# A change to a kernel

A Trainium2 kernel in raw Bass. Each change is traced through the code before it is run; then its result is given, and at the end why.

## The kernel

This version passes the check below.

~~~python
from contextlib import ExitStack
import concourse.bass as bass
from concourse import mybir
P = 128
F32 = mybir.dt.float32
F32R = mybir.dt.float32r
I32 = mybir.dt.int32
ALU = mybir.AluOpType
ACT = mybir.ActivationFunctionType
ONE_HOT = (4, 13, 18, 19, 21, 22, 23, 5, 6, 8)
ROWS = 125
def feature_order(feats):
    return [f for f in range(feats) if f not in ONE_HOT] + list(ONE_HOT)
def chunking(feats):
    half = (feats - 1) // 2
    per_chunk = -(-feats // 3)
    return half, per_chunk
def w1_rows(feats, dense):
    half, per_chunk = chunking(feats)
    order = feature_order(feats)
    pairs = feats * (feats - 1) // 2
    rows = []
    for i in range(feats):
        rows.append(pairs + i if i < dense else -2 if i == dense else -1)
        for k in range(1, half + 1):
            a, b = sorted((order[i], order[(i + k) % feats]))
            rows.append(b * (b - 1) // 2 + a)
    return rows
def dlrm_tower(nc, dense, idx_rows, ids_hot, tables, w1, w2, b2, w3, y):
    T, FEATS = idx_rows.shape[1:]
    D = tables[0].shape[1]
    DENSE = dense.shape[2]
    KR, KC, H1 = w1.shape
    C2 = w3.shape[1]
    H2 = C2 * P
    C1 = H1 // P
    TILE = P
    HALF, PER_CHUNK = chunking(FEATS)
    assert D == P and FEATS == 2 * HALF + 1 and KC * PER_CHUNK == FEATS and KR == PER_CHUNK * (HALF + 1)
    GATHERED = [f for f in range(FEATS) if f not in ONE_HOT]
    GF = len(GATHERED)
    O = len(ONE_HOT)
    QUAD = 4
    QUADS = -(-GF // QUAD)
    EB = 2
    HT = 2
    HALVES = T // HT
    HN = HT * TILE
    TB = 2 * HT
    PITCH = 28
    CH = [tables[f].shape[0] // ROWS for f in ONE_HOT]
    KINDS = sorted(set(CH))
    AT = [sum(CH[:o]) for o in range(O + 1)]
    GROUP = 2
    GROUPS = [c // GROUP for c in CH]
    SLOTS = 6
    LOOK = 1
    IDS = 7
    BANKS = 3
    J = 4
    GROUPS32 = TILE // J
    PER_BANK = GROUPS32 // 2
    WRAP = HALF
    FROWS = FEATS + WRAP
    YB = 2
    assert all(tables[f].shape[0] == ROWS * c and c % GROUP == 0 for f, c in zip(ONE_HOT, CH))
    assert SLOTS >= LOOK * max(GROUPS)
    SPLIT = 112
    RAW = max(CH) * D
    RAWS = HT * TILE * PITCH // RAW
    def quad(q):
        return range(q * QUAD, min(GF, (q + 1) * QUAD))
    def plan(t):
        h, odd = divmod(t, HT)
        last = t == T - 1
        hots = []
        if h + 1 < HALVES:
            first = O * 2 // 5
            hots = [("hot", h + 1, o) for o in (range(first, O) if odd else range(first))]
        parts = 2 if last else 4 if odd else 3
        dots = []
        if t > 0:
            cuts = [GROUPS32 * i // parts for i in range(parts + 1)]
            dots = [("dots", t - 1, a, b) for a, b in zip(cuts, cuts[1:])]
        rest = [(kind, t - 2) for kind in ("flat", "layer1", "layer2", "layer3")] if t > 1 else []
        held = 0 if odd else QUADS - 2
        out = []
        for q in range(QUADS):
            if t > 0:
                out.append(("quad", t, q))
            out += dots[q:q + 1]
            if last and q == 1:
                out += rest[1:]
            elif last and q == 2:
                out += [("ring", t - 1), ("flat", t - 1)]
            elif last and q == 3:
                out += [(kind, t - 1) for kind in ("layer1", "layer2", "layer3")]
            elif not last or q == 0:
                out += rest[q:q + 1]
            if q >= held:
                a, b = q - held, QUADS - held
                out += hots[len(hots) * a // b:len(hots) * (a + 1) // b]
        if t > 0 and not last:
            out.append(("ring", t - 1))
        return out
    HOT0 = [("hot", 0, o) for o in range(O)]
    START = []
    for q in range(QUADS):
        START += HOT0[O * q // QUADS:O * (q + 1) // QUADS] + [("quad", 0, q)]
    END = [("dots", T - 1, 0, GROUPS32), ("ring", T - 1)]
    END += [(kind, T - 1) for kind in ("flat", "layer1", "layer2", "layer3")]
    ORDER = START + [step for t in range(T) for step in plan(t)] + END
    USE = {step: u for u, step in enumerate(step for step in ORDER if step[0] in ("quad", "hot"))}
    TURNED = {step: i + 1 for i, step in enumerate(s for s in USE if s[0] == "quad")}
    HOTS = [step for step in USE if step[0] == "hot"]
    BEFORE = [0]
    for _, _, o in HOTS:
        BEFORE.append(BEFORE[-1] + GROUPS[o])
    READ = {step: n for n, step in enumerate(HOTS)}
    ctx = ExitStack()
    with ctx:
        def sb(name, shape, dt=F32):
            return ctx.enter_context(nc.sbuf_tensor(name, shape, dt))
        def ps(name, shape):
            return ctx.enter_context(nc.psum_tensor(name, shape, F32))
        def sem(name):
            return ctx.enter_context(nc.semaphore(name))
        idx = sb("idx", [P, T, FEATS], I32)
        dense_sb = sb("dense_sb", [P, T, DENSE])
        emb = sb("emb", [P, EB, GF, D])
        tbl = sb("tbl", [P, 2, AT[O], D], F32R)
        ids = sb("ids", [P, IDS, HN], I32)
        one_hot = sb("one_hot", [P, SLOTS, GROUP, HN], F32R)
        row_i = sb("row_i", [P, len(KINDS), max(CH)], I32)
        row_of = sb("row_of", [P, len(KINDS), max(CH)])
        embT = sb("embT", [P, TB, TILE, PITCH])
        flat = sb("flat", [P, FROWS, 32])
        pairs = sb("pairs", [P, 2, FEATS, HALF + 1])
        flatT = sb("flatT", [P, 2, KC, TILE])
        h1T = sb("h1T", [P, C1, TILE])
        h2T = sb("h2T", [P, C2, TILE])
        y_sb = sb("y_sb", [1, 2, YB * TILE])
        w1_sb = sb("w1_sb", [P, KC, H1])
        w2_sb = sb("w2_sb", [P, C1, H2])
        w3_sb = sb("w3_sb", [P, C2])
        b2_sb = sb("b2_sb", [P, C2])
        ident = sb("ident", [P, P])
        embT_feats = embT[:, :, :, :].rearrange("p t c f -> p t f c")
        raw_space = embT[:, HT:TB, :, :].rearrange("p t c f -> p (t c f)")
        def raw(o, a, b):
            return raw_space[a:b, o % RAWS * RAW:o % RAWS * RAW + CH[o] * D]
        embT_ps = [ps(f"embT_ps{i}", [P, 512]) for i in range(BANKS)]
        gram_ps = ps("gram_ps", [P, 2, 512])
        flat_ps = ps("flat_ps", [P, 512])
        h1_ps = ps("h1_ps", [P, 512])
        out_ps = ps("out_ps", [P, 512])
        def by_column(c0, c1):
            view = gram_ps[:, :, 0:PER_BANK * FEATS].rearrange("p b (g c) -> p c b g", c=FEATS)
            return view[:, c0:c1, :, :]
        def ring():
            whole = flat[:, :, :]
            return bass.AP(whole.tensor, whole.offset + 32, [list(whole.ap[0]), [33, FEATS], [32, HALF]])
        ident_zeroed = sem("ident_zeroed")
        ident_ready = sem("ident_ready")
        rows_numbered = sem("rows_numbered")
        rows_ready = sem("rows_ready")
        gram_zeroed = sem("gram_zeroed")
        idx_first = sem("idx_first")
        idx_rest = sem("idx_rest")
        staged = [sem(f"staged{o}") for o in range(O)]
        high_ready = sem("high_ready")
        low_ready = sem("low_ready")
        ids_loaded = [sem(f"ids_loaded{b}") for b in range(IDS)]
        hot_built = sem("hot_built")
        hot_used = sem("hot_used")
        weights_loaded = sem("weights_loaded")
        dense_loaded = sem("dense_loaded")
        gathered = [[sem(f"gathered{b}_{q}") for q in range(QUADS)] for b in range(EB)]
        turned = sem("turned")
        embT_ready = sem("embT_ready")
        dotted = sem("dotted")
        flat_filled = sem("flat_filled")
        dense_placed = sem("dense_placed")
        pairs_ready = sem("pairs_ready")
        flat_turned = sem("flat_turned")
        flatT_ready = sem("flatT_ready")
        h1_summed = sem("h1_summed")
        h1_ready = sem("h1_ready")
        h2_summed = sem("h2_summed")
        h2_ready = sem("h2_ready")
        y_summed = sem("y_summed")
        y_ready = sem("y_ready")
        y_stored = [sem(f"y_stored{b}") for b in range(2)]
        WEIGHTS = 16 * 4
        block = ctx.enter_context(nc.Block())
        def store(sp, b):
            sp.wait_ge(y_ready, YB * (b + 1))
            sp.dma_start(y[b * YB * TILE:(b + 1) * YB * TILE, :].rearrange("n a -> a n"),
                         y_sb[0:1, b % 2, :]).then_inc(y_stored[b % 2], 16)
        @block.sync
        def _(sp):
            def load_ids(n):
                _, h, o = HOTS[n]
                if n >= IDS:
                    sp.wait_ge(hot_built, BEFORE[n - IDS + 1])
                src = ids_hot[o:o + 1, h * HN:(h + 1) * HN].to_broadcast([P, HN])
                sp.dma_start(ids[:, n % IDS, :], src).then_inc(ids_loaded[n % IDS], 16)
            def load_table(o):
                if o >= RAWS:
                    sp.wait_ge(low_ready, o - RAWS + 1)
                rows = tables[ONE_HOT[o]].rearrange("(p c) d -> p (c d)", p=ROWS)
                for a, b in ((0, SPLIT), (SPLIT, ROWS)):
                    sp.dma_start(raw(o, a, b), rows[a:b, :]).then_inc(staged[o], 16)
            sp.dma_start(idx[:, 0, :], idx_rows[:, 0, :]).then_inc(idx_first, 16)
            for o in range(O):
                load_table(o)
                load_ids(o)
                if o == 2:
                    sp.dma_start(idx[:, 1:T, :], idx_rows[:, 1:T, :]).then_inc(idx_rest, 16)
            sp.dma_start(dense_sb[:, :, :], dense).then_inc(dense_loaded, 16)
            sp.dma_start(w1_sb[0:KR, :, :], w1).then_inc(weights_loaded, 16)
            sp.dma_start(w2_sb[:, :, :], w2.rearrange("(k p) n -> p k n", p=P)).then_inc(weights_loaded, 16)
            sp.dma_start(w3_sb[:, :], w3).then_inc(weights_loaded, 16)
            sp.dma_start(b2_sb[:, :], b2).then_inc(weights_loaded, 16)
            stored = 0
            for n in range(O, len(HOTS)):
                if HOTS[n][1] - 1 >= stored + 3:
                    store(sp, stored)
                    stored += 1
                load_ids(n)
            for b in range(stored, T // YB):
                store(sp, b)
            for b in range(2):
                sp.wait_ge(y_stored[b], 16 * (T // YB // 2))
        @block.gpsimd
        def _(pool):
            pool.memset(ident[:, :], 0.0).then_inc(ident_zeroed, 1)
            pool.wait_ge(ident_zeroed, 1)
            pool.affine_select(out=ident[:, :], in_=ident[:, :], compare_op=ALU.not_equal, fill=1.0, base=0,
                               pattern=[[-1, P]], channel_multiplier=1).then_inc(ident_ready, 1)
            for i, c in enumerate(KINDS):
                pool.iota(row_i[:, i, 0:c], pattern=[[1, c]], base=0, channel_multiplier=c).then_inc(rows_numbered, 1)
            for t in range(T):
                if t == 0:
                    pool.wait_ge(idx_first, 16)
                elif t == 1:
                    pool.wait_ge(idx_rest, 16)
                for q in range(QUADS):
                    if t >= EB:
                        pool.wait_ge(turned, TURNED["quad", t - EB, q])
                    for s in quad(q):
                        f = GATHERED[s]
                        pool.indirect_dma_start(
                            emb[:, t % EB, s, :], None, tables[f][:, :],
                            bass.IndirectOffsetOnAxis(ap=idx[:, t, f:f + 1], axis=0),
                        ).then_inc(gathered[t % EB][q], 16)
        @block.tensor
        def _(pe):
            def bank_of(step):
                u = USE[step]
                if u >= BANKS:
                    pe.wait_ge(embT_ready, u - BANKS + 1)
                return embT_ps[u % BANKS]
            def read_table(h, o):
                out = bank_of(("hot", h, o))
                if h == 0:
                    pe.wait_ge(low_ready, o + 1)
                for i in range(GROUPS[o]):
                    k = BEFORE[READ["hot", h, o]] + i
                    pe.wait_ge(hot_built, k + 1)
                    for c in range(GROUP):
                        chunk = i * GROUP + c
                        for part in range(2):
                            mm = pe.matmul(out[:, 0:HN], tbl[0:ROWS, part, AT[o] + chunk, :],
                                           one_hot[0:ROWS, k % SLOTS, c, :],
                                           start=(chunk == 0 and part == 0),
                                           stop=(chunk == CH[o] - 1 and part == 1))
                    mm.then_inc(hot_used, 1)
            def turn(t, q):
                pe.wait_ge(gathered[t % EB][q], 16 * len(quad(q)) * (t // EB + 1))
                out = bank_of(("quad", t, q))
                for i, s in enumerate(quad(q)):
                    mm = pe.transpose(out[:, i * P:(i + 1) * P], emb[:, t % EB, s, :], ident[:, :])
                mm.then_inc(turned, 1)
            def dots(t, first, end):
                if first == 0:
                    uses = [USE["quad", t, QUADS - 1], USE["hot", t // HT, O - 1]]
                    pe.wait_ge(embT_ready, max(uses) + 1)
                    if t == 0:
                        pe.wait_ge(gram_zeroed, 1)
                    else:
                        pe.wait_ge(flat_filled, 2 * t)
                for g in range(first, end):
                    b, at = divmod(g, PER_BANK)
                    for j in range(J):
                        rows = embT[:, t % TB, j * GROUPS32 + g, 0:FEATS]
                        mm = pe.matmul(gram_ps[32 * j:32 * j + FEATS, b, at * FEATS:(at + 1) * FEATS], rows, rows,
                                       start=True, stop=True)
                if end == GROUPS32:
                    mm.then_inc(dotted, 1)
            def turn_flat(t):
                pe.wait_ge(pairs_ready, t + 1)
                pe.wait_ge(dense_placed, t + 1)
                if t > 0:
                    pe.wait_ge(flatT_ready, t)
                rows = pairs[:, t % 2, :, :].rearrange("p i n -> p (i n)")
                for k in range(KC):
                    mm = pe.transpose(flat_ps[0:KR, k * TILE:(k + 1) * TILE], rows[:, k * KR:(k + 1) * KR], ident[:, :])
                mm.then_inc(flat_turned, 1)
            def layer1(t):
                pe.wait_ge(flatT_ready, t + 1)
                if t == 0:
                    pe.wait_ge(weights_loaded, WEIGHTS)
                else:
                    pe.wait_ge(h1_ready, t)
                for c in range(C1):
                    for k in range(KC):
                        mm = pe.matmul(h1_ps[:, c * TILE:(c + 1) * TILE], w1_sb[0:KR, k, c * P:(c + 1) * P],
                                       flatT[0:KR, t % 2, k, :], start=(k == 0), stop=(k == KC - 1))
                mm.then_inc(h1_summed, 1)
            def layer2(t):
                pe.wait_ge(h1_ready, t + 1)
                if t > 0:
                    pe.wait_ge(y_ready, t)
                for c in range(C2):
                    for k in range(C1):
                        mm = pe.matmul(out_ps[:, c * TILE:(c + 1) * TILE], w2_sb[:, k, c * P:(c + 1) * P],
                                       h1T[:, k, :], start=(k == 0), stop=(k == C1 - 1))
                mm.then_inc(h2_summed, 1)
            def layer3(t):
                pe.wait_ge(h2_ready, C2 * (t + 1))
                for k in range(C2):
                    mm = pe.matmul(out_ps[0:1, C2 * TILE:(C2 + 1) * TILE], w3_sb[:, k:k + 1], h2T[:, k, :],
                                   start=(k == 0), stop=(k == C2 - 1))
                mm.then_inc(y_summed, 1)
            pe.wait_ge(ident_ready, 1)
            for kind, *of in ORDER:
                if kind == "quad":
                    turn(*of)
                elif kind == "hot":
                    read_table(*of)
                elif kind == "dots":
                    dots(*of)
                elif kind == "flat":
                    turn_flat(*of)
                elif kind == "layer1":
                    layer1(*of)
                elif kind == "layer2":
                    layer2(*of)
                elif kind == "layer3":
                    layer3(*of)
        @block.vector
        def _(dve):
            def split_low(o):
                dve.wait_ge(high_ready, o + 1)
                dve.tensor_tensor(tbl[0:ROWS, 1, AT[o]:AT[o + 1], :],
                                  raw(o, 0, ROWS).rearrange("p (c d) -> p c d", d=D),
                                  tbl[0:ROWS, 0, AT[o]:AT[o + 1], :].bitcast(F32),
                                  ALU.subtract).then_inc(low_ready, 1)
            def build(n):
                _, _, o = HOTS[n]
                dve.wait_ge(ids_loaded[n % IDS], 16 * (n // IDS + 1))
                for i in range(GROUPS[o]):
                    k = BEFORE[n] + i
                    if k >= SLOTS:
                        dve.wait_ge(hot_used, k - SLOTS + 1)
                    for c in range(GROUP):
                        chunk = i * GROUP + c
                        done = dve.tensor_scalar(one_hot[0:ROWS, k % SLOTS, c, :], ids[0:ROWS, n % IDS, :],
                                                 row_of[0:ROWS, KINDS.index(CH[o]), chunk:chunk + 1], None,
                                                 ALU.is_equal)
                    done.then_inc(hot_built, 1)
            def place_dense(t):
                if t == 0:
                    dve.wait_ge(dense_loaded, 16)
                if t >= 2:
                    dve.wait_ge(flat_turned, t - 1)
                dve.tensor_copy(pairs[:, t % 2, 0:DENSE, 0], dense_sb[:, t, :]).then_inc(dense_placed, 1)
            def fill_flat(t):
                dve.wait_ge(dotted, t + 1)
                if t > 0:
                    dve.wait_ge(pairs_ready, t)
                dve.transpose(flat[:, 0:FEATS, :], by_column(0, FEATS)).then_inc(flat_filled, 1)
                dve.transpose(flat[:, FEATS:FROWS, :], by_column(0, WRAP)).then_inc(flat_filled, 1)
            dve.memset(pairs[:, :, DENSE + 1:FEATS, 0], 0.0)
            dve.memset(pairs[:, :, DENSE:DENSE + 1, 0], 1.0)
            dve.memset(gram_ps[:, :, :], 0.0).then_inc(gram_zeroed, 1)
            dve.wait_ge(rows_numbered, len(KINDS))
            for i, c in enumerate(KINDS):
                dve.tensor_copy(row_of[:, i, 0:c], row_i[:, i, 0:c]).then_inc(rows_ready, 1)
            dve.wait_ge(rows_ready, len(KINDS))
            for o in range(O):
                split_low(o)
                build(o)
            for kind, *of in ORDER:
                if kind == "hot" and READ["hot", of[0], of[1]] + LOOK >= O:
                    n = READ["hot", of[0], of[1]] + LOOK
                    if n < len(HOTS):
                        build(n)
                elif kind == "dots" and of[2] == GROUPS32:
                    fill_flat(of[0])
                    place_dense(of[0])
        @block.scalar
        def _(act):
            def split_high(o):
                act.wait_ge(staged[o], 32)
                act.copy(tbl[0:ROWS, 0, AT[o]:AT[o + 1], :],
                         raw(o, 0, ROWS).rearrange("p (c d) -> p c d", d=D)).then_inc(high_ready, 1)
            def copy_hot(h, o):
                n = READ["hot", h, o]
                if h == 1:
                    act.wait_ge(low_ready, O)
                elif h > 1:
                    act.wait_ge(dotted, HT * (h - 1))
                act.wait_ge(hot_used, BEFORE[n + 1])
                at = h % 2 * HT
                act.copy(embT_feats[:, at:at + HT, GF + o, :],
                         embT_ps[USE["hot", h, o] % BANKS][:, 0:HN].rearrange("p (t c) -> p t c", t=HT),
                         ).then_inc(embT_ready, 1)
            def copy_quad(t, q):
                n = len(quad(q))
                act.wait_ge(turned, TURNED["quad", t, q])
                act.copy(embT_feats[:, t % TB, quad(q)[0]:quad(q)[0] + n, :],
                         embT_ps[USE["quad", t, q] % BANKS][:, 0:n * P].rearrange("p (f c) -> p f c", f=n),
                         ).then_inc(embT_ready, 1)
            def copy_ring(t):
                act.wait_ge(flat_filled, 2 * (t + 1))
                if t >= 2:
                    act.wait_ge(flat_turned, t - 1)
                act.copy(pairs[:, t % 2, :, 1:HALF + 1], ring()).then_inc(pairs_ready, 1)
            def copy_flat(t):
                act.wait_ge(flat_turned, t + 1)
                act.copy(flatT[0:KR, t % 2, :, :],
                         flat_ps[0:KR, 0:KC * TILE].rearrange("p (k c) -> p k c", k=KC)).then_inc(flatT_ready, 1)
            def relu1(t):
                act.wait_ge(h1_summed, t + 1)
                act.activation(h1T[:, :, :], h1_ps[:, 0:C1 * TILE].rearrange("p (k c) -> p k c", k=C1),
                               ACT.Relu).then_inc(h1_ready, 1)
            def relu2(t):
                act.wait_ge(h2_summed, t + 1)
                if t == 0:
                    act.wait_ge(weights_loaded, WEIGHTS)
                for c in range(C2):
                    act.activation(h2T[:, c, :], out_ps[:, c * TILE:(c + 1) * TILE], ACT.Relu,
                                   bias=b2_sb[:, c:c + 1]).then_inc(h2_ready, 1)
            def copy_y(t):
                act.wait_ge(y_summed, t + 1)
                b = t // YB
                if b >= 2:
                    act.wait_ge(y_stored[b % 2], 16 * (b // 2))
                act.copy(y_sb[0:1, b % 2, t % YB * TILE:(t % YB + 1) * TILE],
                         out_ps[0:1, C2 * TILE:(C2 + 1) * TILE]).then_inc(y_ready, 1)
            ahead = 1
            split_high(0)
            for kind, *of in ORDER:
                if kind == "hot" and ahead < O:
                    split_high(ahead)
                    ahead += 1
                if kind == "quad":
                    copy_quad(*of)
                elif kind == "hot":
                    copy_hot(*of)
                elif kind == "ring":
                    copy_ring(*of)
                elif kind == "flat":
                    copy_flat(*of)
                elif kind == "layer1":
                    relu1(*of)
                elif kind == "layer2":
                    relu2(*of)
                elif kind == "layer3":
                    copy_y(*of)
def kernel(**inputs):
    import numpy as np
    import concourse.bacc as bacc
    from concourse.bass_utils import run_bass_kernel_spmd
    arrays = {name: np.ascontiguousarray(a) for name, a in inputs.items()}
    batch, feats = arrays["ids"].shape
    ids, dense = arrays.pop("ids"), arrays.pop("dense_ctx")
    arrays["idx_rows"] = np.ascontiguousarray(ids.reshape(-1, P, feats).transpose(1, 0, 2))
    arrays["ids_hot"] = np.ascontiguousarray(ids.T[list(ONE_HOT)])
    arrays["dense_rows"] = np.ascontiguousarray(dense.reshape(-1, P, dense.shape[1]).transpose(1, 0, 2))
    w1, b1 = arrays.pop("W_top1"), arrays.pop("b_top1")
    rows = np.concatenate([w1, np.zeros_like(b1)[None], b1[None]])
    half, per_chunk = chunking(feats)
    order = [len(w1) if r == -1 else len(w1) + 1 if r == -2 else r for r in w1_rows(feats, dense.shape[1])]
    arrays["W1_ring"] = np.ascontiguousarray(
        rows[order].reshape(-1, per_chunk * (half + 1), w1.shape[1]).transpose(1, 0, 2))
    for name in ("b_top2", "W_top3"):
        arrays[name] = np.ascontiguousarray(arrays[name].reshape(-1, P).T)
    nc = bacc.Bacc("TRN2", target_bir_lowering=False, num_devices=1)
    ap = {name: nc.dram_tensor(f"in_{name}", a.shape, mybir.dt.from_np(a.dtype), kind="ExternalInput").ap()
          for name, a in arrays.items()}
    y = nc.dram_tensor("out_y", (batch, 1), F32, kind="ExternalOutput").ap()
    dlrm_tower(nc, ap["dense_rows"], ap["idx_rows"], ap["ids_hot"], [ap[f"tbl_{f}"] for f in range(feats)],
               ap["W1_ring"], ap["W_top2"], ap["b_top2"], ap["W_top3"], y)
    r = run_bass_kernel_spmd(nc, [{f"in_{name}": a for name, a in arrays.items()}], core_ids=[0])
    return r.results[0]["out_y"]
~~~

## The check

Each version is built for the chip and then run in the instruction-level simulator with its race detector on. The run must end, and the outputs must be finite and agree with the reference within bounds. A version can fail by a data race, a semaphore race, a deadlock, NaN or inf, wrong values, a read of memory that it has not written, or a refusal by the build. The simulator fills memory that was never written with NaN and refuses most reads of bytes that still belong to an earlier tile. The race detector takes semaphore waits and drains, with what follows from them, as order. Queue order serves between TensorE's matmuls and transposes, except in the row-tile case below; on another engine it does not order a compute instruction's write after an earlier compute instruction's read, whatever the distance. It also counts as data races, when nothing orders them, two engines on one PSUM bank and 32-partition quadrant, reads included; two matmuls from different row tiles of one tiling mode into one bank and quadrant; and two Pool instructions in which different Q7 cores both read or both write the same 16 partitions, the cores being counted from each operand's start partition. A wait on an engine's compute instruction covers its earlier compute instructions. Most reads of SBUF or PSUM bytes last written under another tensor's name are refused, padding included.

## Change 1, to the kernel above

~~~diff
--- before.py
+++ after.py
@@ -31,8 +31,7 @@
     D = tables[0].shape[1]
     DENSE = dense.shape[2]
     KR, KC, H1 = w1.shape
-    C2 = w3.shape[1]
-    H2 = C2 * P
+    H2 = w2.shape[1]
     C1 = H1 // P
     TILE = P
     HALF, PER_CHUNK = chunking(FEATS)
@@ -47,7 +46,7 @@
     HALVES = T // HT
     HN = HT * TILE
     TB = 2 * HT
-    PITCH = 28
+    PITCH = FEATS
     CH = [tables[f].shape[0] // ROWS for f in ONE_HOT]
     KINDS = sorted(set(CH))
     AT = [sum(CH[:o]) for o in range(O + 1)]
@@ -55,14 +54,13 @@
     GROUPS = [c // GROUP for c in CH]
     SLOTS = 6
     LOOK = 1
-    IDS = 7
+    IDS = 6
     BANKS = 3
     J = 4
     GROUPS32 = TILE // J
     PER_BANK = GROUPS32 // 2
     WRAP = HALF
     FROWS = FEATS + WRAP
-    YB = 2
     assert all(tables[f].shape[0] == ROWS * c and c % GROUP == 0 for f, c in zip(ONE_HOT, CH))
     assert SLOTS >= LOOK * max(GROUPS)
     SPLIT = 112
@@ -71,45 +69,43 @@
     def quad(q):
         return range(q * QUAD, min(GF, (q + 1) * QUAD))
     def plan(t):
-        h, odd = divmod(t, HT)
-        last = t == T - 1
+        h, odd = divmod(t + 1, HT)
+        odd = 1 - odd
         hots = []
-        if h + 1 < HALVES:
-            first = O * 2 // 5
-            hots = [("hot", h + 1, o) for o in (range(first, O) if odd else range(first))]
-        parts = 2 if last else 4 if odd else 3
-        dots = []
-        if t > 0:
-            cuts = [GROUPS32 * i // parts for i in range(parts + 1)]
-            dots = [("dots", t - 1, a, b) for a, b in zip(cuts, cuts[1:])]
-        rest = [(kind, t - 2) for kind in ("flat", "layer1", "layer2", "layer3")] if t > 1 else []
-        held = 0 if odd else QUADS - 2
+        if t == 0:
+            hots = HOT0
+        elif h < HALVES:
+            hots = [("hot", h, o) for o in (range(O // 2) if odd else range(O // 2, O))]
+        cuts = [GROUPS32 * i // 4 for i in range(5)]
+        dots = [("dots", t - 1, a, b) for a, b in zip(cuts, cuts[1:])] if t > 0 else []
+        after = [[] for _ in range(QUADS)]
+        if t > 1:
+            after[0].append(("flat", t - 2))
+        if t > 2 and odd:
+            after[1].append(("layer1", t - 3))
+            after[2].append(("layer1", t - 2))
+        elif t > 2:
+            after[1].append(("layer2", t - 4))
+            after[2].append(("layer2", t - 3))
+        if t == T - 1:
+            after[3] += [("layer2", t - 3), ("ring", t - 1), ("flat", t - 1), ("layer2", t - 2)]
         out = []
         for q in range(QUADS):
+            mine = hots[len(hots) * q // QUADS:len(hots) * (q + 1) // QUADS]
+            if t == 0:
+                out += mine
+            out.append(("quad", t, q))
+            out += dots[q:q + 1]
+            out += after[q]
             if t > 0:
-                out.append(("quad", t, q))
-            out += dots[q:q + 1]
-            if last and q == 1:
-                out += rest[1:]
-            elif last and q == 2:
-                out += [("ring", t - 1), ("flat", t - 1)]
-            elif last and q == 3:
-                out += [(kind, t - 1) for kind in ("layer1", "layer2", "layer3")]
-            elif not last or q == 0:
-                out += rest[q:q + 1]
-            if q >= held:
-                a, b = q - held, QUADS - held
-                out += hots[len(hots) * a // b:len(hots) * (a + 1) // b]
-        if t > 0 and not last:
+                out += mine
+        if 0 < t < T - 1:
             out.append(("ring", t - 1))
         return out
     HOT0 = [("hot", 0, o) for o in range(O)]
-    START = []
-    for q in range(QUADS):
-        START += HOT0[O * q // QUADS:O * (q + 1) // QUADS] + [("quad", 0, q)]
-    END = [("dots", T - 1, 0, GROUPS32), ("ring", T - 1)]
-    END += [(kind, T - 1) for kind in ("flat", "layer1", "layer2", "layer3")]
-    ORDER = START + [step for t in range(T) for step in plan(t)] + END
+    END = [("dots", T - 1, 0, GROUPS32), ("layer1", T - 2), ("ring", T - 1), ("flat", T - 1), ("layer2", T - 2),
+           ("layer1", T - 1), ("layer2", T - 1)]
+    ORDER = [step for t in range(T) for step in plan(t)] + END
     USE = {step: u for u, step in enumerate(step for step in ORDER if step[0] in ("quad", "hot"))}
     TURNED = {step: i + 1 for i, step in enumerate(s for s in USE if s[0] == "quad")}
     HOTS = [step for step in USE if step[0] == "hot"]
@@ -136,14 +132,14 @@
         embT = sb("embT", [P, TB, TILE, PITCH])
         flat = sb("flat", [P, FROWS, 32])
         pairs = sb("pairs", [P, 2, FEATS, HALF + 1])
-        flatT = sb("flatT", [P, 2, KC, TILE])
-        h1T = sb("h1T", [P, C1, TILE])
-        h2T = sb("h2T", [P, C2, TILE])
-        y_sb = sb("y_sb", [1, 2, YB * TILE])
+        flatT = sb("flatT", [P, KC, HT * TILE])
+        h1T = sb("h1T", [P, C1, HT * TILE])
+        h2 = sb("h2", [P, H2])
+        y_sb = sb("y_sb", [P, T])
         w1_sb = sb("w1_sb", [P, KC, H1])
         w2_sb = sb("w2_sb", [P, C1, H2])
-        w3_sb = sb("w3_sb", [P, C2])
-        b2_sb = sb("b2_sb", [P, C2])
+        w3_sb = sb("w3_sb", [P, H2])
+        b2_sb = sb("b2_sb", [P, H2])
         ident = sb("ident", [P, P])
         embT_feats = embT[:, :, :, :].rearrange("p t c f -> p t f c")
         raw_space = embT[:, HT:TB, :, :].rearrange("p t c f -> p (t c f)")
@@ -153,7 +149,7 @@
         gram_ps = ps("gram_ps", [P, 2, 512])
         flat_ps = ps("flat_ps", [P, 512])
         h1_ps = ps("h1_ps", [P, 512])
-        out_ps = ps("out_ps", [P, 512])
+        h2_ps = ps("h2_ps", [P, H2])
         def by_column(c0, c1):
             view = gram_ps[:, :, 0:PER_BANK * FEATS].rearrange("p b (g c) -> p c b g", c=FEATS)
             return view[:, c0:c1, :, :]
@@ -168,6 +164,7 @@
         idx_first = sem("idx_first")
         idx_rest = sem("idx_rest")
         staged = [sem(f"staged{o}") for o in range(O)]
+        ids_as_floats = sem("ids_as_floats")
         high_ready = sem("high_ready")
         low_ready = sem("low_ready")
         ids_loaded = [sem(f"ids_loaded{b}") for b in range(IDS)]
@@ -188,15 +185,15 @@
         h1_ready = sem("h1_ready")
         h2_summed = sem("h2_summed")
         h2_ready = sem("h2_ready")
-        y_summed = sem("y_summed")
         y_ready = sem("y_ready")
-        y_stored = [sem(f"y_stored{b}") for b in range(2)]
+        y_stored = sem("y_stored")
         WEIGHTS = 16 * 4
         block = ctx.enter_context(nc.Block())
-        def store(sp, b):
-            sp.wait_ge(y_ready, YB * (b + 1))
-            sp.dma_start(y[b * YB * TILE:(b + 1) * YB * TILE, :].rearrange("n a -> a n"),
-                         y_sb[0:1, b % 2, :]).then_inc(y_stored[b % 2], 16)
+        def halves_of(t):
+            return t if t >= T - HT else t // HT * HT + HT - 1
+        def store(sp, t):
+            sp.wait_ge(y_ready, t + 1)
+            sp.dma_start(y[t * TILE:(t + 1) * TILE, :], y_sb[:, t:t + 1]).then_inc(y_stored, 16)
         @block.sync
         def _(sp):
             def load_ids(n):
@@ -220,18 +217,17 @@
             sp.dma_start(dense_sb[:, :, :], dense).then_inc(dense_loaded, 16)
             sp.dma_start(w1_sb[0:KR, :, :], w1).then_inc(weights_loaded, 16)
             sp.dma_start(w2_sb[:, :, :], w2.rearrange("(k p) n -> p k n", p=P)).then_inc(weights_loaded, 16)
-            sp.dma_start(w3_sb[:, :], w3).then_inc(weights_loaded, 16)
-            sp.dma_start(b2_sb[:, :], b2).then_inc(weights_loaded, 16)
+            sp.dma_start(w3_sb[:, :], w3.to_broadcast([P, H2])).then_inc(weights_loaded, 16)
+            sp.dma_start(b2_sb[:, :], b2.to_broadcast([P, H2])).then_inc(weights_loaded, 16)
             stored = 0
             for n in range(O, len(HOTS)):
-                if HOTS[n][1] - 1 >= stored + 3:
+                while HT * HOTS[n][1] - 1 >= stored + 7:
                     store(sp, stored)
                     stored += 1
                 load_ids(n)
-            for b in range(stored, T // YB):
-                store(sp, b)
-            for b in range(2):
-                sp.wait_ge(y_stored[b], 16 * (T // YB // 2))
+            for t in range(stored, T):
+                store(sp, t)
+            sp.wait_ge(y_stored, 16 * T)
         @block.gpsimd
         def _(pool):
             pool.memset(ident[:, :], 0.0).then_inc(ident_zeroed, 1)
@@ -307,32 +303,30 @@
                 for k in range(KC):
                     mm = pe.transpose(flat_ps[0:KR, k * TILE:(k + 1) * TILE], rows[:, k * KR:(k + 1) * KR], ident[:, :])
                 mm.then_inc(flat_turned, 1)
-            def layer1(t):
-                pe.wait_ge(flatT_ready, t + 1)
-                if t == 0:
+            def layer1(n):
+                alone = n >= T - HT
+                pe.wait_ge(flatT_ready, n + 1 if alone else n // HT * HT + HT)
+                if n == 0:
                     pe.wait_ge(weights_loaded, WEIGHTS)
                 else:
-                    pe.wait_ge(h1_ready, t)
-                for c in range(C1):
+                    pe.wait_ge(h1_ready, n)
+                width = TILE if alone else HT * TILE
+                x = flatT[0:KR, :, n % HT * TILE:(n % HT + 1) * TILE] if alone else flatT[0:KR, :, :]
+                first, count = (0, C1) if alone else (n % HT * C1 // HT, C1 // HT)
+                for i in range(count):
+                    c = first + i
                     for k in range(KC):
-                        mm = pe.matmul(h1_ps[:, c * TILE:(c + 1) * TILE], w1_sb[0:KR, k, c * P:(c + 1) * P],
-                                       flatT[0:KR, t % 2, k, :], start=(k == 0), stop=(k == KC - 1))
+                        mm = pe.matmul(h1_ps[:, i * width:(i + 1) * width], w1_sb[0:KR, k, c * P:(c + 1) * P],
+                                       x[:, k, :], start=(k == 0), stop=(k == KC - 1))
                 mm.then_inc(h1_summed, 1)
             def layer2(t):
-                pe.wait_ge(h1_ready, t + 1)
+                pe.wait_ge(h1_ready, halves_of(t) + 1)
                 if t > 0:
-                    pe.wait_ge(y_ready, t)
-                for c in range(C2):
-                    for k in range(C1):
-                        mm = pe.matmul(out_ps[:, c * TILE:(c + 1) * TILE], w2_sb[:, k, c * P:(c + 1) * P],
-                                       h1T[:, k, :], start=(k == 0), stop=(k == C1 - 1))
+                    pe.wait_ge(h2_ready, t)
+                for k in range(C1):
+                    mm = pe.matmul(h2_ps[:, :], h1T[:, k, t % HT * TILE:(t % HT + 1) * TILE], w2_sb[:, k, :],
+                                   start=(k == 0), stop=(k == C1 - 1))
                 mm.then_inc(h2_summed, 1)
-            def layer3(t):
-                pe.wait_ge(h2_ready, C2 * (t + 1))
-                for k in range(C2):
-                    mm = pe.matmul(out_ps[0:1, C2 * TILE:(C2 + 1) * TILE], w3_sb[:, k:k + 1], h2T[:, k, :],
-                                   start=(k == 0), stop=(k == C2 - 1))
-                mm.then_inc(y_summed, 1)
             pe.wait_ge(ident_ready, 1)
             for kind, *of in ORDER:
                 if kind == "quad":
@@ -347,8 +341,6 @@
                     layer1(*of)
                 elif kind == "layer2":
                     layer2(*of)
-                elif kind == "layer3":
-                    layer3(*of)
         @block.vector
         def _(dve):
             def split_low(o):
@@ -359,14 +351,19 @@
                                   ALU.subtract).then_inc(low_ready, 1)
             def build(n):
                 _, _, o = HOTS[n]
-                dve.wait_ge(ids_loaded[n % IDS], 16 * (n // IDS + 1))
+                of = ids[0:ROWS, n % IDS, :]
+                if n < O:
+                    dve.wait_ge(ids_as_floats, n + 1)
+                    of = of.bitcast(F32)
+                else:
+                    dve.wait_ge(ids_loaded[n % IDS], 16 * (n // IDS + 1))
                 for i in range(GROUPS[o]):
                     k = BEFORE[n] + i
                     if k >= SLOTS:
                         dve.wait_ge(hot_used, k - SLOTS + 1)
                     for c in range(GROUP):
                         chunk = i * GROUP + c
-                        done = dve.tensor_scalar(one_hot[0:ROWS, k % SLOTS, c, :], ids[0:ROWS, n % IDS, :],
+                        done = dve.tensor_scalar(one_hot[0:ROWS, k % SLOTS, c, :], of,
                                                  row_of[0:ROWS, KINDS.index(CH[o]), chunk:chunk + 1], None,
                                                  ALU.is_equal)
                     done.then_inc(hot_built, 1)
@@ -376,6 +373,16 @@
                 if t >= 2:
                     dve.wait_ge(flat_turned, t - 1)
                 dve.tensor_copy(pairs[:, t % 2, 0:DENSE, 0], dense_sb[:, t, :]).then_inc(dense_placed, 1)
+            def layer3(t):
+                dve.wait_ge(h2_summed, t + 1)
+                if t == 0:
+                    dve.wait_ge(weights_loaded, WEIGHTS)
+                else:
+                    dve.wait_ge(y_ready, t)
+                dve.tensor_tensor(h2[:, :], h2_ps[:, :], b2_sb[:, :], ALU.add).then_inc(h2_ready, 1)
+                dve.wait_ge(h2_ready, t + 1)
+                dve.scalar_tensor_tensor(h2[:, :], h2[:, :], 0.0, w3_sb[:, :], ALU.max, ALU.mult,
+                                         accum_out=y_sb[:, t:t + 1]).then_inc(y_ready, 1)
             def fill_flat(t):
                 dve.wait_ge(dotted, t + 1)
                 if t > 0:
@@ -400,12 +407,17 @@
                 elif kind == "dots" and of[2] == GROUPS32:
                     fill_flat(of[0])
                     place_dense(of[0])
+                elif kind == "layer2":
+                    layer3(*of)
         @block.scalar
         def _(act):
             def split_high(o):
                 act.wait_ge(staged[o], 32)
                 act.copy(tbl[0:ROWS, 0, AT[o]:AT[o + 1], :],
                          raw(o, 0, ROWS).rearrange("p (c d) -> p c d", d=D)).then_inc(high_ready, 1)
+            def float_ids(n):
+                act.wait_ge(ids_loaded[n % IDS], 16 * (n // IDS + 1))
+                act.copy(ids[0:ROWS, n % IDS, :].bitcast(F32), ids[0:ROWS, n % IDS, :]).then_inc(ids_as_floats, 1)
             def copy_hot(h, o):
                 n = READ["hot", h, o]
                 if h == 1:
@@ -430,31 +442,25 @@
                 act.copy(pairs[:, t % 2, :, 1:HALF + 1], ring()).then_inc(pairs_ready, 1)
             def copy_flat(t):
                 act.wait_ge(flat_turned, t + 1)
-                act.copy(flatT[0:KR, t % 2, :, :],
+                act.copy(flatT[0:KR, :, t % HT * TILE:(t % HT + 1) * TILE],
                          flat_ps[0:KR, 0:KC * TILE].rearrange("p (k c) -> p k c", k=KC)).then_inc(flatT_ready, 1)
-            def relu1(t):
-                act.wait_ge(h1_summed, t + 1)
-                act.activation(h1T[:, :, :], h1_ps[:, 0:C1 * TILE].rearrange("p (k c) -> p k c", k=C1),
-                               ACT.Relu).then_inc(h1_ready, 1)
-            def relu2(t):
-                act.wait_ge(h2_summed, t + 1)
-                if t == 0:
-                    act.wait_ge(weights_loaded, WEIGHTS)
-                for c in range(C2):
-                    act.activation(h2T[:, c, :], out_ps[:, c * TILE:(c + 1) * TILE], ACT.Relu,
-                                   bias=b2_sb[:, c:c + 1]).then_inc(h2_ready, 1)
-            def copy_y(t):
-                act.wait_ge(y_summed, t + 1)
-                b = t // YB
-                if b >= 2:
-                    act.wait_ge(y_stored[b % 2], 16 * (b // 2))
-                act.copy(y_sb[0:1, b % 2, t % YB * TILE:(t % YB + 1) * TILE],
-                         out_ps[0:1, C2 * TILE:(C2 + 1) * TILE]).then_inc(y_ready, 1)
+            def relu1(n):
+                act.wait_ge(h1_summed, n + 1)
+                if n >= T - HT:
+                    act.activation(h1T[:, :, n % HT * TILE:(n % HT + 1) * TILE],
+                                   h1_ps[:, :].rearrange("p (k c) -> p k c", k=C1), ACT.Relu).then_inc(h1_ready, 1)
+                else:
+                    first = n % HT * C1 // HT
+                    act.activation(h1T[:, first:first + C1 // HT, :],
+                                   h1_ps[:, :].rearrange("p (k c) -> p k c", k=C1 // HT),
+                                   ACT.Relu).then_inc(h1_ready, 1)
             ahead = 1
             split_high(0)
+            float_ids(0)
             for kind, *of in ORDER:
                 if kind == "hot" and ahead < O:
                     split_high(ahead)
+                    float_ids(ahead)
                     ahead += 1
                 if kind == "quad":
                     copy_quad(*of)
@@ -466,10 +472,6 @@
                     copy_flat(*of)
                 elif kind == "layer1":
                     relu1(*of)
-                elif kind == "layer2":
-                    relu2(*of)
-                elif kind == "layer3":
-                    copy_y(*of)
 def kernel(**inputs):
     import numpy as np
     import concourse.bacc as bacc
@@ -487,7 +489,7 @@
     arrays["W1_ring"] = np.ascontiguousarray(
         rows[order].reshape(-1, per_chunk * (half + 1), w1.shape[1]).transpose(1, 0, 2))
     for name in ("b_top2", "W_top3"):
-        arrays[name] = np.ascontiguousarray(arrays[name].reshape(-1, P).T)
+        arrays[name] = arrays[name].reshape(1, -1)
     nc = bacc.Bacc("TRN2", target_bir_lowering=False, num_devices=1)
     ap = {name: nc.dram_tensor(f"in_{name}", a.shape, mybir.dt.from_np(a.dtype), kind="ExternalInput").ap()
           for name, a in arrays.items()}
~~~

### Trace

1. The hunks, in order.
- `H2 = w2.shape[1]`; `C2` is gone. `PITCH = FEATS`, `IDS = 6`, `YB` is gone.
- `plan` and `END` are rewritten: hot steps of half h move, layer1 and layer2 go in pairs, and layer3 leaves ORDER.
- Buffers: `flatT` [P, KC, 256], `h1T` [P, C1, 256], `h2` [P, H2], `y_sb` [P, T], `w3_sb` and `b2_sb` [P, H2]. PSUM: `h2_ps` [P, H2] replaces `out_ps`.
- Semaphores: `ids_as_floats` is new, `y_stored` is single, `y_summed` is gone. Stores go one tile at a time.
- PE `layer1(n)` and `layer2(t)`, DVE `build` and `layer3`, Act `float_ids`, `copy_flat` and `relu1` change. On the host, b2 and w3 become one row each.

2. Shapes. The assert and `PITCH = 28` fit FEATS = 27: HALF = 13, PER_CHUNK = 9, KC = 3, KR = 126, O = 10, GF = 17, QUADS = 5. The old `C2 + 1` blocks of 128 fit one bank, so H2 is at most 384. C1 is not printed; `C1 * TILE` fitted 512 columns. `h1_ps[:, :].rearrange(... k=C1)` needs C1 = 4 to give 128 columns, and then two blocks of 256 fill the bank in paired mode. C1 = 4 is assumed; nothing printed contradicts it.

3. Pitch 27. `raw_space` holds 256*27 = 6912 floats and RAWS is derived from it, so raw slots stay inside. Each embT row read is 27 contiguous floats at a 4-byte aligned start. `load_table(o)` still waits on `low_ready`, and `split_low` waited on `high_ready`, so both readers are finished. Closed.

4. ORDER. t=0: `divmod(1,2)`, hots = HOT0, two before each quad. t=1: h=1, odd=1, hots (1,0..4). t=2: h=1, odd=0, hots (1,5..9). t=3: (2,0..4). In general half h lies in tiles 2h-1 and 2h. t=T-1 gives h=HALVES and no hots. dots(2h) begins in plan(2h+1), after hot (h,9); its wait is `max(uses) + 1`. Good.

5. Does copy_quad overwrite an embT tile still in use? It has no wait on `dotted` of its own. Tile t=2h or 2h+1 reuses the slot of 2h-4 or 2h-3. Act ran copy_hot(h,0) in plan(2h-1), which waited for `dotted >= 2h-2`, covering tiles through 2h-3. For h=1 it waited for `low_ready >= O`, so the raw bytes in slots 2 and 3 are free before quad (2,0). The dots(2h-3) it needs ended in plan(2h-2), so there is no cycle either.

6. Are all flat and layer steps present once? flat(0..T-3) come in plans 2..T-1, flat(T-2) in plan(T-1), flat(T-1) in END. layer1: t=3 gives 0 and 1; t=T-1 gives T-4 and T-3; END gives T-2 and T-1. layer2: t=4 gives 0 and 1; t=T-2 gives T-6 and T-5; the last plan gives T-4 and T-3; END the rest. ring(0..T-3) come at plan ends, ring(T-2) after the fourth dots piece, which is `dots[3]` at q=3. Complete.

7. flatT. layer1(0) waits for flatT_ready 2; flat(1) is at q0 of plan(3), before it. copy_flat(2) in plan(4) overwrites half 0: Act already waited for h1_summed 2 in relu1(1). copy_flat(T-2) follows relu1(T-3). copy_flat(T-1) writes half 1 while layer1(T-2) reads half 0 only. Closed.

8. h1T lost Act's waits on h2_summed. relu1(2) in plan(5) overwrites blocks 0..1, read by layer2(0) and layer2(1) in plan(4). Is it ordered? It waits for h1_summed 3, incremented by layer1(2), issued on PE after layer2(1). The TensorE skill page says matmuls complete in program order, and the check lets a wait cover earlier instructions. relu1(T-2) writes half 0, last read by layer2(T-4); relu1(T-1) writes half 1, last read by layer2(T-3). Both precede the relevant layer1. layer2 waits for `halves_of(t) + 1`: 2 for tiles 0 and 1, T-1 and T for the last two. Closed.

9. PSUM. Seven full banks precede `h2_ps`, which starts bank 7 and uses at most 1536 bytes. layer2(t) waits for `h2_ready >= t`, incremented by the DVE add that read tile t-1. DVE reads after h2_summed t+1. h1_ps: layer1(n) waits for h1_ready n. No two engines meet on a bank.

10. DVE layer3. The add takes one PSUM and one SBUF input, which is legal. For t>0 the wait for y_ready t orders its write after the previous in-place read of h2. `dve.wait_ge(h2_ready, t + 1)` covers the read-after-write that the VectorE skill page warns of. The multiply has two SBUF inputs starting at partition 0, hence one quadrant. Values: relu(x W2 + b2) times w3, summed over the free axis into column t. Batch is on partitions because h1T is stationary. The accumulator's default of addition is not printed, but it is the natural meaning. w3 and b2 arrive by `to_broadcast([P, H2])` from [1, H2] rows, and weights_loaded 64 is awaited at t=0.

11. ids. float_ids(n) waits for ids_loaded, converts in place on partitions 0..124, and build(n) waits for ids_as_floats n+1 and reads through bitcast under the same name. load_ids(6) overwrites slot 0 after hot_built BEFORE[1], which follows build(0), which follows the conversion. n=10 goes to slot 4 after build(4), and build(10) waits for 32 and reads integers. n=6..9 are converted at the second count, 32. `ahead` reaches 10 within HOT0, so all ten are converted. Only one load per ids_loaded semaphore is in flight.

12. Deadlock at start: Act at hot i needs load_ids(i+1), which needs build(i-5); DVE has that already. Lookahead: build(r+1) needs hot_used no later than hot r, since SLOTS covers a hot's groups. At plan(4), DVE builds (2,6) before layer3(0), so PE reaches layer2(0) and later hot(2,6).

13. Deadlock on SP: before loading (h,0) it stores tiles up to 2h-8, and layer2(2h-8) is in plan(2h-4). Hots there belong to half h-2, and the lookahead reaches (h-1,0), already loaded. h=4: tile 0 needs plan(4). No cycle. `y_stored` is awaited only at the full 16*T, so completions cannot be confused; y_sb columns are distinct.

14. Space with C1=4, H2=256: embT -2048, ids -1024, h1T +2048, y_sb -2048+4T, w3 and b2 +2032, h2 unchanged: -1040+4T bytes. No growth for T up to 260.

15. Nothing found fails. The riskiest new access is relu1 over h1T without a wait on layer2, closed by `act.wait_ge(h1_summed, n + 1)` together with PE order. What remains open is the accumulator form of the DVE multiply and the unprinted C1. The forecast is a pass.

Verdict before the run: it passes the check (chance of passing: 86 in 100).

### Result

The version passed the check. It also gave the right result on a Trainium2 chip.

## Why change 1 passed

A near version failed with a data race:

~~~text
PsumBankConflict: PSUM bank conflict (core 0): PE WRITE(h2_ps) and the earlier DVE READ(h2_ps) both use PSUM bank 7, partitions 0-31, and nothing orders them: the earlier instruction is DVE instruction #253 and engine PE is only synchronized with DVE instructions through #252.
Prior Instruction I-6229 : DVE TensorTensor wait:S[weights_loaded]>=64 out=[dt.float32@h2_set:[[256, 128], [1, 256]]] in=[dt.float32@h2_ps_set:[[512, 128], [1, 256]], dt.float32@b2_sb_set:[[256, 128], [1, 256]]] op=AluOpType.add  update:S[h2_ready]++1
[cut]
~~~

From that version to this one:

~~~diff
--- before.py
+++ after.py
@@ -89,5 +89,5 @@
             after[2].append(("layer2", t - 3))
         if t == T - 1:
-            after[3] += [("ring", t - 1), ("layer2", t - 3), ("layer2", t - 2), ("flat", t - 1)]
+            after[3] += [("layer2", t - 3), ("ring", t - 1), ("flat", t - 1), ("layer2", t - 2)]
         out = []
         for q in range(QUADS):
@@ -136,5 +136,4 @@
         h1T = sb("h1T", [P, C1, HT * TILE])
         h2 = sb("h2", [P, H2])
-        y_parts = sb("y_parts", [P, H2])
         y_sb = sb("y_sb", [P, T])
         w1_sb = sb("w1_sb", [P, KC, H1])
@@ -151,5 +150,5 @@
         flat_ps = ps("flat_ps", [P, 512])
         h1_ps = ps("h1_ps", [P, 512])
-        h2_ps = ps("h2_ps", [P, 2, H2])
+        h2_ps = ps("h2_ps", [P, H2])
         def by_column(c0, c1):
             view = gram_ps[:, :, 0:PER_BANK * FEATS].rearrange("p b (g c) -> p c b g", c=FEATS)
@@ -323,8 +322,8 @@
             def layer2(t):
                 pe.wait_ge(h1_ready, halves_of(t) + 1)
-                if t >= 2:
-                    pe.wait_ge(h2_ready, t - 1)
+                if t > 0:
+                    pe.wait_ge(h2_ready, t)
                 for k in range(C1):
-                    mm = pe.matmul(h2_ps[:, t % 2, :], h1T[:, k, t % HT * TILE:(t % HT + 1) * TILE], w2_sb[:, k, :],
+                    mm = pe.matmul(h2_ps[:, :], h1T[:, k, t % HT * TILE:(t % HT + 1) * TILE], w2_sb[:, k, :],
                                    start=(k == 0), stop=(k == C1 - 1))
                 mm.then_inc(h2_summed, 1)
@@ -379,7 +378,9 @@
                 if t == 0:
                     dve.wait_ge(weights_loaded, WEIGHTS)
-                dve.tensor_tensor(h2[:, :], h2_ps[:, t % 2, :], b2_sb[:, :], ALU.add).then_inc(h2_ready, 1)
+                else:
+                    dve.wait_ge(y_ready, t)
+                dve.tensor_tensor(h2[:, :], h2_ps[:, :], b2_sb[:, :], ALU.add).then_inc(h2_ready, 1)
                 dve.wait_ge(h2_ready, t + 1)
-                dve.scalar_tensor_tensor(y_parts[:, :], h2[:, :], 0.0, w3_sb[:, :], ALU.max, ALU.mult,
+                dve.scalar_tensor_tensor(h2[:, :], h2[:, :], 0.0, w3_sb[:, :], ALU.max, ALU.mult,
                                          accum_out=y_sb[:, t:t + 1]).then_inc(y_ready, 1)
             def fill_flat(t):
~~~

The easiest place to break is `h2_ps`, which, like `gram_ps`, passes directly between PE and DVE; the `out_ps` that it replaces was read by Act. It has one buffer. `pe.wait_ge(h2_ready, t)` before the matmuls of `layer2(t)` makes PE wait for the add that reads tile t-1, and `dve.wait_ge(h2_summed, t + 1)` holds the add until the matmuls end.

The near version split the tensor as `[P, 2, H2]` and waited only `if t >= 2`, for `h2_ready` of t-1. Its message prints a row step of 512 and a width of 256. Both halves therefore take 2 x 256 x 4 = 2048 bytes, one whole bank. Alternating `t % 2` separates the columns but not the banks.

The blamed add waits for `weights_loaded`, so it is the add of t = 0. The PE write is likely `layer2(1)`, which had no `h2_ready` wait at all, and the message says PE was synchronized only through #252.

The deciding rule, that two engines on one PSUM bank and quadrant need order even at different addresses, comes from the check's text, the message and the PSUM skill page. No chip run of the near version is shown; by that page such an overlap raises a collision error there.

The other reuse, `relu1` over `h1T`, holds because `h1_summed` comes from matmuls issued after the `layer2` readers.

The trace in hindsight. The forecast was right. Step 9 decides the spot where the near version failed: seven banks (3 + 2 + 1 + 1) precede `h2_ps`, and `h2_ready >= t` orders the DVE read before the next write. Step 8 closes the other real risk. Step 2 rested on an unprinted C1, assumed to be 4, and steps 2 and 9 bounded H2 by 384; the near message fixes H2 at 256, the value step 14 used. Step 10 assumed that the accumulator adds. The pass supports that reading of `accum_out` and shows that the views with C1 fit. Step 15 ranked `h1T` as the riskiest access, while the near run shows `h2_ps` to be the one that broke.

To carry over. When a PSUM tensor passed from PE to another engine is split in two or merged, add up the bytes of both halves: if they share a bank and quadrant, each write must wait for the immediately preceding tile's read, not the one before it.
